# A change to a kernel

A Trainium2 kernel in raw Bass. Each change is traced through the code before it is run; then its result is given, and at the end why.

## The inputs

From the reference program:

~~~python
kernel_name = 'mk_xattn_seq_d1_seqx_r8_5d478d'
_drawn_inputs = setup_inputs
def setup_inputs(seed: int=0):
    np.random.seed(seed)
    _w = jnp.asarray
    def _rec_inputs():
        import jax
        import jax.numpy as jnp
        _rk = jax.random.key(seed)
        x = -0.0002928 + 1 * jax.random.normal(jax.random.fold_in(_rk, 1), (1, 1024, 128), jnp.float32)
        _lenS = 1024 - jax.random.randint(jax.random.fold_in(_rk, 7), (1,), 0, max(1, 1024 // 4) + 1, jnp.int32)
        _lenS2 = 6404 - jax.random.randint(jax.random.fold_in(_rk, 8), (1,), 0, max(1, 6404 // 4) + 1, jnp.int32)
        _ctx_1024P = jax.random.normal(jax.random.fold_in(_rk, 11), (1, 16, 128), jnp.float32)
        _ctx_1024c = jax.random.dirichlet(jax.random.fold_in(_rk, 511), 0.3 * jnp.ones((16,), jnp.float32), (1, 6404))
        _ctx_1024t = jnp.einsum('bsk,bkd->bsd', _ctx_1024c, _ctx_1024P)
        _ctx_1024t = _ctx_1024t * jax.lax.rsqrt(jnp.mean(jnp.square(_ctx_1024t)) + 1e-12) * 0.953939
        ctx_1024 = -1.39393e-06 + 0.999914 * (_ctx_1024t + 0.3 * jax.random.normal(jax.random.fold_in(_rk, 611), (1, 6404, 128), jnp.float32))
        return (x, ctx_1024)
    x, ctx_1024 = _rec_inputs()
    def _L0_xattn_setup():
        import jax, jax.numpy as jnp
        import numpy as np
        N_HEADS, D_MODEL, D_K, D_V = (16, 128, 64, 64)
        B, S = (2, 256)
        key = jax.random.key(seed)
        k = jax.random.split(key, 7)
        s = 1.0 / np.sqrt(D_MODEL)
        return {'input_Q': jax.random.normal(k[0], (B, S, D_MODEL), jnp.float32), 'input_K': jax.random.normal(k[1], (B, S, D_MODEL), jnp.float32), 'input_V': jax.random.normal(k[2], (B, S, D_MODEL), jnp.float32), 'W_Q': jax.random.normal(k[3], (D_MODEL, N_HEADS * D_K), jnp.float32) * s, 'W_K': jax.random.normal(k[4], (D_MODEL, N_HEADS * D_K), jnp.float32) * s, 'W_V': jax.random.normal(k[5], (D_MODEL, N_HEADS * D_V), jnp.float32) * s, 'W_O': jax.random.normal(k[6], (N_HEADS * D_V, D_MODEL), jnp.float32) * s}
    _L0_xattn_all = _L0_xattn_setup()
    _L0_xattn_in = {k: v for k, v in _L0_xattn_all.items() if k in ('W_Q', 'W_K', 'W_V', 'W_O')}
    del _L0_xattn_all
    return {'x': x, 'ctx_1024': ctx_1024, 'L0_xattn_W_Q': _L0_xattn_in['W_Q'], 'L0_xattn_W_K': _L0_xattn_in['W_K'], 'L0_xattn_W_V': _L0_xattn_in['W_V'], 'L0_xattn_W_O': _L0_xattn_in['W_O']}
def setup_inputs(seed=0):
    import zlib
    import numpy as np
    out = dict(_drawn_inputs(seed))
    spreads = {}
    factors = {}
    for name, (base, spread) in spreads.items():
        noise = np.random.default_rng([zlib.crc32(name.encode()), seed]).standard_normal(out[name].shape)
        drawn = base * np.exp(spread * noise) if base else spread * noise
        out[name] = jnp.asarray(drawn.astype(out[name].dtype))
    for name, factor in factors.items():
        out[name] = (out[name] * factor).astype(out[name].dtype)
    return out
~~~

## The kernel

This version passes the check below. Parts that the changes do not touch are left out, as marked.

~~~python
import concourse.bass as bass
from concourse import mybir
from contextlib import ExitStack
F32 = mybir.dt.float32
F32R = mybir.dt.float32r
I32 = mybir.dt.int32
ALU = mybir.AluOpType
ACT = mybir.ActivationFunctionType
AX = mybir.AxisListType
def cross_attention_kernel(nc: bass.Bass, xT: bass.AP, x: bass.AP, ctxT: bass.AP, w_q: bass.AP,
                           w_k: bass.AP, w_v: bass.AP, w_o: bass.AP, out: bass.AP):
    D, NQ = xT.shape
    NK = ctxT.shape[1]
    HD = w_q.shape[1]
    DH = 64
    PAIRS = HD // (2 * DH)
    SCALE = float(DH) ** -0.5
    P = 128
    QH = 512
    NQH = NQ // QH
    QT = NQ // P
    CHUNKS = -(-NK // P)
    LAST_KEYS = NK - (CHUNKS - 1) * P
    BLOCK = 4
    BK = BLOCK * P
    FULL_BLOCKS = NK // BK
    TAIL_KEYS = NK - FULL_BLOCKS * BK
    TAIL_COLS = (CHUNKS - FULL_BLOCKS * BLOCK) * P
    RING = 3
    TAIL_SLOT = RING
    RING_COLS = RING * BK + TAIL_COLS
    LOOP_STEPS = RING * BLOCK
    LOOPS = FULL_BLOCKS // RING - 1
    FIRST_STRAIGHT = 1 + LOOPS * LOOP_STEPS
    assert CHUNKS % RING == 0 and FULL_BLOCKS % RING == 0 and PAIRS % 2 == 0
    EPS = 1e-5
    SUM_MOST, SUM_LEAST = 1e20, 1e-20
    Q_STEPS = [FIRST_STRAIGHT, FIRST_STRAIGHT + 1, FIRST_STRAIGHT + 2, FIRST_STRAIGHT + 4]
    K_NEXT_STEP = BLOCK * FULL_BLOCKS
    INV_PIECES = 4
    INV_STEPS = [FIRST_STRAIGHT + 5, FIRST_STRAIGHT + 6, FIRST_STRAIGHT + 8, FIRST_STRAIGHT + 9]
    LIMIT_STEPS = [FIRST_STRAIGHT + 10, FIRST_STRAIGHT + 12]
    def slot_of(b):
        return TAIL_SLOT if b == FULL_BLOCKS else b % RING
    def straight_uses(last):
        uses = []
        for c in range(CHUNKS):
            if c % BLOCK == 0 and c // BLOCK < FULL_BLOCKS:
                uses.append((c, ("k", c // BLOCK + 1)))
            if not last and c in Q_STEPS:
                uses.append((c, ("q", Q_STEPS.index(c))))
            if not last and c == K_NEXT_STEP:
                uses.append((c, ("k", 0)))
        return uses
    PRO_USES = 5
    PAIR_USES = len(straight_uses(False))
    NEXT_STEP_USE = {last: {c: (n, w) for n, (c, w) in enumerate(straight_uses(last))} for last in (False, True)}
    ctx = ExitStack()
    with ctx:
        def sb(name, shape, dt=F32):
            return ctx.enter_context(nc.sbuf_tensor(name, shape, dt))
        def pb(name, shape):
            return ctx.enter_context(nc.psum_tensor(name, shape, F32))
        def sem(name):
            return ctx.enter_context(nc.semaphore(name))
# ... lines 66 to 70 left out
        wv_sb = sb("wv_sb", [P, 2, 2 * DH])
        ctx_ring = sb("ctx_ring", [P, RING_COLS])
        k_parts = sb("k_parts", [P, 2, RING_COLS], F32R)
        q_parts = sb("q_parts", [P, 2, 2, 2, NQ], F32R)
        probs = sb("probs", [P, max(RING * 2 * NQ, CHUNKS * P)])
        v_ring = sb("v_ring", [P, RING, 2 * DH])
        sums = sb("sums", [P, 2, 2, NQ])
        o_raw = sb("o_raw", [P, NQ])
        inv_sum = sb("inv_sum", [P, NQ])
# ... lines 80 to 104 left out
        p_view = probs[:, 0:RING * 2 * NQ].rearrange("p (s h q) -> p s h q", s=RING, h=2)
        s_ps = pb("s_ps", [P, 2, NQ])
        o_ps = pb("o_ps", [P, NQ])
        kq_ps = pb("kq_ps", [P, QH])
        v_ps = pb("v_ps", [P, QH])
# ... lines 110 to 112 left out
        w_loaded = [sem(f"w_loaded{i}") for i in range(2)]
        ctx_loaded = [sem(f"ctx_loaded{i}") for i in range(RING + 1)]
        consts_ready = sem("consts_ready")
        kq_proj_done = sem("kq_proj_done")
        kq_high_ready = sem("kq_high_ready")
        kq_split = sem("kq_split")
        v_proj_done = sem("v_proj_done")
        v_ready = sem("v_ready")
        scores_ready = sem("scores_ready")
        probs_ready = sem("probs_ready")
        sums_done = sem("sums_done")
        pv_done = sem("pv_done")
        o_raw_ready = sem("o_raw_ready")
# ... lines 126 to 157 left out
        PV_CREDIT, SUM_CREDIT = RING, 2 * RING
        def use(pair, n):
            return PRO_USES + PAIR_USES * pair + n + 1
        def k_use(b, last):
            return [n for n, (_, w) in enumerate(straight_uses(last)) if w == ("k", b)][0]
        def run_pairs(eng, body):
            body(0, 0, True, False)
            with eng.Fori(0, PAIRS // 2 - 1) as i:
                for parity in (1, 0):
                    body(2 * i + (1 if parity else 2), parity, False, False)
            body(PAIRS - 1, 1, False, True)
        def run_steps(eng, step):
            step(0, 0, False)
            with eng.Fori(0, LOOPS) as j:
                for k in range(1, 1 + LOOP_STEPS):
                    step(LOOP_STEPS * j + k, k, True)
            for c in range(FIRST_STRAIGHT, CHUNKS):
                step(c, c, False)
        def cols_of(k, looped):
            b = k // BLOCK
            s = b % RING if looped else slot_of(b)
            return s * BK + (k % BLOCK) * P
        G_CHUNKS_TAIL = CHUNKS - FULL_BLOCKS * BLOCK
        G_BLOCKS = FULL_BLOCKS + 1
        G_TAKES = G_BLOCKS + CHUNKS
        def g_loops(eng, per_pair, per_tile, per_head):
            with eng.Fori(0, PAIRS) as pair:
                per_pair(pair)
                with eng.Fori(0, QT) as t:
                    per_tile(pair, t)
                    for head in range(2):
                        per_head(pair, t, head, 2 * QT * pair + 2 * t + head)
        def g_blocks(eng, body):
            with eng.Fori(0, FULL_BLOCKS) as b:
                body(b, 0)
            body(FULL_BLOCKS, TAIL_SLOT)
        def g_nothing(*_):
            pass
        def if_general(eng, program):
            eng.wait_ge(choice_ready, 1)
            chosen = eng.value_load(use_general[0:1, 0:1], min_val=0, max_val=1)
            with eng.If(chosen > 0):
                program()
        block = ctx.enter_context(nc.Block())
        @block.sync
        def _(sp):
            def load_w(pair, parity):
                cols = bass.ds(pair * 2 * DH, 2 * DH)
                src_q = w_q[:, cols].rearrange("p (h n) -> p h n", h=2)
                for copy in range(2):
                    sp.dma_start(wq_dup[:, parity, :, copy, :], src_q).then_inc(w_loaded[parity], 16)
                sp.dma_start(wk_sb[:, parity, :], w_k[:, cols]).then_inc(w_loaded[parity], 16)
                sp.dma_start(wv_sb[:, parity, :], w_v[:, cols]).then_inc(w_loaded[parity], 16)
            def load_ctx(b, s):
                n = TAIL_KEYS if s == TAIL_SLOT else BK
                sp.dma_start(ctx_ring[:, s * BK:s * BK + n],
                             ctxT[:, bass.ds(b * BK, n)]).then_inc(ctx_loaded[s], 16)
            load_w(0, 0)
            sp.dma_start(xT_sb[:, :], xT).then_inc(x_loaded, 16)
            for b in range(RING):
                load_ctx(b, b)
            load_w(1, 1)
            load_ctx(FULL_BLOCKS, TAIL_SLOT)
            sp.dma_start(x_sb[:, :, :], x.rearrange("(t p) d -> p t d", p=P)).then_inc(xres_loaded, 16)
            sp.dma_start(wo_sb[:, :, :], w_o.rearrange("(t p) d -> p t d", p=P)).then_inc(xres_loaded, 16)
            def rest_of_pair(pair, loop_eng):
                with loop_eng.Fori(1, FULL_BLOCKS // RING) as j:
                    for s in range(RING):
                        sp.wait_ge(v_proj_done, CHUNKS * pair + BLOCK * RING * j + (BLOCK * (s - RING) + BLOCK))
                        load_ctx(RING * j + s, s)
            rest_of_pair(0, sp)
            with sp.Fori(0, PAIRS // 2 - 1) as i:
                for parity in (1, 0):
                    pair = 2 * i + (1 if parity else 2)
                    for b in range(RING):
                        sp.wait_ge(v_proj_done, CHUNKS * pair - CHUNKS + BLOCK * (b + FULL_BLOCKS - RING + 1))
                        load_ctx(b, b)
                    sp.wait_ge(v_proj_done, CHUNKS * pair)
                    load_w(pair + 1, 1 - parity)
                    load_ctx(FULL_BLOCKS, TAIL_SLOT)
                    rest_of_pair(pair, sp)
            for b in range(RING):
                sp.wait_ge(v_proj_done, CHUNKS * (PAIRS - 2) + BLOCK * (b + FULL_BLOCKS - RING + 1))
                load_ctx(b, b)
            sp.wait_ge(v_proj_done, CHUNKS * (PAIRS - 1))
            load_ctx(FULL_BLOCKS, TAIL_SLOT)
            rest_of_pair(PAIRS - 1, sp)
            def general():
                def load_weights(pair):
                    sp.wait_ge(g_taken, G_TAKES * 2 * QT * pair + 1)
                    for n, w in enumerate((w_q, w_k, w_v)):
                        sp.dma_start(g_w[:, n, :], w[:, bass.ds(pair * 2 * DH, 2 * DH)]).then_inc(g_w_loaded, 16)
                def load_blocks(pair, t, head, n):
                    for taken, step in ((0, 1), (G_BLOCKS, BLOCK)):
                        with sp.Fori(0, FULL_BLOCKS) as b:
                            sp.wait_ge(g_taken, G_TAKES * n + b * step + taken + 1)
                            sp.dma_start(ctx_ring[:, 0:BK], ctxT[:, bass.ds(b * BK, BK)]).then_inc(g_ctx_loaded, 16)
                g_loops(sp, load_weights, g_nothing, load_blocks)
# ... lines 256 to 279 left out
        def _(pe):
            pe.sem_inc(pv_done, PV_CREDIT)
            def project_k(b_slot, parity, uses_before, first_use=False):
                n = TAIL_COLS if b_slot == TAIL_SLOT else BK
                pe.wait_ge(kq_split, uses_before)
                nc.tensor.matmul(kq_ps[:, 0:n], wk_sb[:, parity, :], ctx_ring[:, b_slot * BK:b_slot * BK + n],
                                 start=True, stop=True).then_inc(kq_proj_done, 1)
            def project_q(n, parity, uses_before):
                head, h = n // NQH, n % NQH
                if uses_before is not None:
                    pe.wait_ge(kq_split, uses_before)
                nc.tensor.matmul(kq_ps[:, :], wq_dup[:, parity, head, :, :].rearrange("p c n -> p (c n)"),
                                 xT_sb[:, h * QH:(h + 1) * QH], start=True, stop=True).then_inc(kq_proj_done, 1)
            def project_v(cols, parity, before):
                if before is not None:
                    pe.wait_ge(v_ready, before)
                nc.tensor.matmul(v_ps[:, 0:2 * DH], ctx_ring[:, cols:cols + P], wv_sb[:, parity, :],
                                 start=True, stop=True).then_inc(v_proj_done, 1)
            def scores(cols, parity, exps_before):
                for head in range(2):
                    if exps_before is not None:
                        pe.wait_ge(probs_ready, exps_before + head + 1)
                    for h in range(NQH):
                        q = slice(h * QH, (h + 1) * QH)
                        for part in range(2):
                            last = nc.tensor.matmul(s_ps[:, head, q], k_parts[:, head, cols:cols + P],
                                                    q_parts[:, parity, head, part, q],
                                                    start=(part == 0), stop=(part == 1))
                    last.then_inc(scores_ready, 1)
            def pv(p_slot, start, stop):
                for h in range(NQH):
                    q = slice(h * QH, (h + 1) * QH)
                    for head in range(2):
                        rows = slice(head * DH, (head + 1) * DH)
                        last = nc.tensor.matmul(o_ps[rows, q], v_ring[:, p_slot, rows], p_view[:, p_slot, head, q],
                                                start=start, stop=stop)
                last.then_inc(pv_done, 1)
            pe.wait_ge(w_loaded[0], 64)
            pe.wait_ge(x_loaded, 16)
            for n in range(4):
                project_q(n, 0, n if n else None)
            pe.wait_ge(ctx_loaded[0], 16)
            project_k(0, 0, 4)
            project_v(0, 0, None)
            pe.wait_ge(kq_split, PRO_USES)
            scores(0, 0, None)
            def pair_body(pair, parity, first, last):
                step_uses = NEXT_STEP_USE[last]
                g0 = CHUNKS * pair
                if not first:
                    pe.wait_ge(den_taken, NQH * pair)
                def step(c, k, looped):
                    following = k + 1
                    at_end = not looped and following == CHUNKS
                    g = g0 + c
                    if at_end:
                        if not last:
                            pe.wait_ge(kq_split, use(pair, PAIR_USES - 1))
                            scores(0, 1 - parity, 2 * g)
                    else:
                        if following % BLOCK == 0:
                            if looped:
                                pe.wait_ge(kq_split, use(pair, 0) + (c - k) // BLOCK + (k + 1) // BLOCK - 1)
                            else:
                                pe.wait_ge(kq_split, use(pair, k_use(following // BLOCK, last)))
                        scores(cols_of(following, looped), parity, 2 * g)
                    if looped and k % BLOCK == 0:
                        s = (k // BLOCK + 1) % RING
                        loops_before = (c - k) // LOOP_STEPS
                        pe.wait_ge(ctx_loaded[s], (loops_before + (k // BLOCK + 1) // RING + 1
                                                   + pair * (FULL_BLOCKS // RING)) * 16)
                        project_k(s, parity, use(pair, 0) + (c - k) // BLOCK + k // BLOCK - 1)
                    if not looped and c in step_uses:
                        n, (what, b) = step_uses[c]
                        if what == "q":
                            if b == 0:
                                pe.wait_ge(w_loaded[1 - parity], w_need(pair, parity, first))
                            project_q(b, 1 - parity, use(pair, n) - 1)
                        elif b == 0:
                            pe.wait_ge(ctx_loaded[0], (pair + 1) * (16 * (FULL_BLOCKS // RING)) + 16)
                            project_k(0, 1 - parity, use(pair, n) - 1)
                        else:
                            s = slot_of(b)
                            if s == TAIL_SLOT:
                                if first:
                                    pe.wait_ge(consts_ready, 2)
                                pe.wait_ge(ctx_loaded[s], pair * 16 + 16)
                            else:
                                pe.wait_ge(ctx_loaded[s], pair * (16 * (FULL_BLOCKS // RING)) + 16 * (b // RING + 1))
                            project_k(s, parity, use(pair, n) - 1)
                    if at_end:
                        if not last:
                            project_v(0, 1 - parity, g + 1)
                    else:
                        project_v(cols_of(following, looped), parity, g + 1)
                    if not looped and k == 0 and not first:
                        pe.wait_ge(o_raw_ready, NQH * pair)
                    pe.wait_ge(v_ready, g + 1)
                    if at_end and last:
                        pe.wait_ge(probs_ready, 2 * g + 2)
                    pv(k % RING, not looped and k == 0, at_end)
                run_steps(pe, step)
                pe.wait_ge(sums_done, 2 * (g0 + CHUNKS) + SUM_CREDIT)
                if first:
                    pe.wait_ge(consts_ready, 2)
                for h in range(NQH):
                    if h == 0:
                        pe.wait_ge(kq_split, use(pair, len(straight_uses(last)) - 1))
                    else:
                        pe.wait_ge(v_ready, g0 + CHUNKS + (0 if last else 1))
                    for head in range(2):
                        rows = slice(head * DH, (head + 1) * DH)
                        last_mm = nc.tensor.matmul(den_ps[h][rows, :], ones[:, :],
                                                   sums[:, parity, head, h * QH:(h + 1) * QH], start=True, stop=True)
                    last_mm.then_inc(den_done, 1)
            def w_need(pair, parity, first):
                return 64 if first else 32 * pair + (32 + 64 if parity else 64)
            run_pairs(pe, pair_body)
            pe.wait_ge(exact_ready, 1)
            nc.tensor.matmul(s_ps[0:1, 0, 0:1], exact[:, :], ones[:, 0:1], start=True, stop=True).then_inc(exact_counted, 1)
            def general():
                pe.wait_ge(identity_ready, 2)
                def queries(pair, t):
                    pe.wait_ge(g_w_loaded, 48 * pair + 48)
                    pe.wait_ge(g_taken, G_TAKES * 2 * QT * pair + G_TAKES * 2 * t + 1)
                    nc.tensor.matmul(kq_ps[:, 0:P], g_w[:, 0, :], xT_sb[:, bass.ds(t * P, P)],
                                     start=True, stop=True).then_inc(g_q_done, 1)
# ... lines 407 to 448 left out
        def _(act):
            def high_k(slot):
                n = TAIL_COLS if slot == TAIL_SLOT else BK
                cols = slice(slot * BK, slot * BK + n)
                nc.scalar.activation(k_parts[0:DH, 0, cols], kq_ps[0:DH, 0:n], ACT.Copy)
                nc.scalar.activation(k_parts[DH:P, 1, cols], kq_ps[DH:P, 0:n], ACT.Copy).then_inc(kq_high_ready, 1)
            def high_q(n, parity):
                head, h = n // NQH, n % NQH
                nc.scalar.activation(q_parts[:, parity, head, 0, h * QH:(h + 1) * QH], kq_ps[:, :],
                                     ACT.Copy).then_inc(kq_high_ready, 1)
            def exps(g, p_slot):
                act.wait_ge(pv_done, g + (PV_CREDIT - RING + 1))
                act.wait_ge(sums_done, 2 * g + (SUM_CREDIT - 2 * RING + 2))
                for head in range(2):
                    act.wait_ge(scores_ready, 2 * g + head + 1)
                    nc.scalar.activation(p_view[:, p_slot, head, :], s_ps[:, head, :], ACT.Exp,
                                         scale=SCALE).then_inc(probs_ready, 1)
            for n in range(4):
                act.wait_ge(kq_proj_done, n + 1)
                high_q(n, 0)
            act.wait_ge(kq_proj_done, PRO_USES)
            high_k(0)
            exps(0, 0)
            def pair_body(pair, parity, first, last):
                g0 = CHUNKS * pair
                step_uses = NEXT_STEP_USE[last]
                def step(c, k, looped):
                    at_end = not looped and k + 1 == CHUNKS
                    if not (at_end and last):
                        exps(g0 + c + 1, (k + 1) % RING)
                    if looped and k % BLOCK == 0:
                        act.wait_ge(kq_proj_done, use(pair, 0) + (c - k) // BLOCK + k // BLOCK)
                        high_k((k // BLOCK + 1) % RING)
                    if not looped and c in step_uses:
                        n, (what, b) = step_uses[c]
                        act.wait_ge(kq_proj_done, use(pair, n))
                        if what == "q":
                            high_q(b, 1 - parity)
                        else:
                            high_k(slot_of(b))
                run_steps(act, step)
                act.wait_ge(pv_done, g0 + CHUNKS + PV_CREDIT)
                for h in range(NQH):
                    if not first:
                        act.wait_ge(norm_done, NQH * (pair - 1) + h + 1)
                    nc.scalar.activation(o_raw[:, h * QH:(h + 1) * QH], o_ps[:, h * QH:(h + 1) * QH],
                                         ACT.Copy).then_inc(o_raw_ready, 1)
            run_pairs(act, pair_body)
            def general():
                def head_of_tile(pair, t, head, n):
                    def copy_k(b, slot):
                        cols = TAIL_COLS if slot == TAIL_SLOT else BK
                        act.wait_ge(g_k_done, G_BLOCKS * n + b + 1)
                        nc.scalar.activation(g_k[:, 0:cols], kq_ps[:, 0:cols], ACT.Copy).then_inc(g_k_ready, 1)
                    g_blocks(act, copy_k)
                    act.wait_ge(g_row_step, 5 * n + 2)
                    nc.scalar.activation(g_row[:, 0:NK], g_row[:, 0:NK], ACT.Exp, bias=g_bias[:, 0:1], scale=SCALE,
                                         accum_out=g_sum[:, 0:1]).then_inc(g_exp_done, 1)
                    def copy_vp(b, slot):
                        for m in range(G_CHUNKS_TAIL if slot == TAIL_SLOT else BLOCK):
                            act.wait_ge(g_vp_done, CHUNKS * n + BLOCK * b + m + 1)
                            nc.scalar.activation(g_v[:, :], v_ps[:, 0:2 * DH], ACT.Copy)
                            nc.scalar.activation(g_pT[:, :], kq_ps[:, 0:P], ACT.Copy).then_inc(g_vp_ready, 1)
                    g_blocks(act, copy_vp)
                g_loops(act, g_nothing, g_nothing, head_of_tile)
# ... lines 514 to 517 left out
        def _(dve):
            dve.sem_inc(sums_done, SUM_CREDIT)
            def low_k(slot):
                n = TAIL_COLS if slot == TAIL_SLOT else BK
                cols = slice(slot * BK, slot * BK + n)
                nc.vector.tensor_tensor(out=k_parts[DH:P, 0, cols], in0=kq_ps[0:DH, 0:n],
                                        in1=k_parts[0:DH, 0, cols].bitcast(F32), op=ALU.subtract)
                nc.vector.tensor_tensor(out=k_parts[0:DH, 1, cols], in0=kq_ps[DH:P, 0:n],
                                        in1=k_parts[DH:P, 1, cols].bitcast(F32), op=ALU.subtract).then_inc(kq_split, 1)
            def low_q(n, parity):
                head, h = n // NQH, n % NQH
                q = slice(h * QH, (h + 1) * QH)
                nc.vector.tensor_tensor(out=q_parts[:, parity, head, 1, q], in0=kq_ps[:, :],
                                        in1=q_parts[:, parity, head, 0, q].bitcast(F32),
                                        op=ALU.subtract).then_inc(kq_split, 1)
            def take_v(g, slot):
                dve.wait_ge(v_proj_done, g + 1)
                dve.wait_ge(pv_done, g + (PV_CREDIT - RING + 1))
                nc.vector.tensor_copy(v_ring[:, slot, :], v_ps[:, 0:2 * DH]).then_inc(v_ready, 1)
            def add_sums(g, p_slot, parity, new, rows):
                for head in range(2):
                    dve.wait_ge(probs_ready, 2 * g + head + 1)
                    if new:
                        nc.vector.tensor_copy(sums[:, parity, head, :], p_view[:, p_slot, head, :]).then_inc(sums_done, 1)
                    else:
                        dve.wait_ge(sums_done, 2 * g + head + (SUM_CREDIT - 1))
                        nc.vector.tensor_tensor(out=sums[0:rows, parity, head, :], in0=sums[0:rows, parity, head, :],
                                                in1=p_view[0:rows, p_slot, head, :], op=ALU.add).then_inc(sums_done, 1)
            def invert_sums(pair, n):
                w = NQ // INV_PIECES
                dve.wait_ge(den_taken, NQH * pair + n * NQH // INV_PIECES + 1)
                nc.vector.reciprocal(inv_sum[:, n * w:(n + 1) * w], inv_sum[:, n * w:(n + 1) * w]).then_inc(inv_ready, 1)
            def find_limit(pair, n):
                dve.wait_ge(inv_ready, INV_PIECES * pair + INV_PIECES)
                nc.vector.tensor_reduce(out=limits[:, n, bass.ds(pair, 1)], in_=inv_sum[:, :], axis=AX.X,
                                        op=(ALU.max, ALU.min)[n]).then_inc(limits_done, 1)
            for n in range(4):
                dve.wait_ge(kq_high_ready, n + 1)
                low_q(n, 0)
            dve.wait_ge(kq_high_ready, PRO_USES)
            low_k(0)
            take_v(0, 0)
            add_sums(0, 0, 0, True, P)
            def pair_body(pair, parity, first, last):
                g0 = CHUNKS * pair
                step_uses = NEXT_STEP_USE[last]
                def step(c, k, looped):
                    at_end = not looped and k + 1 == CHUNKS
                    g = g0 + c + 1
                    if not (at_end and last):
                        take_v(g, (k + 1) % RING)
                        if at_end:
                            add_sums(g, 0, 1 - parity, True, P)
                        else:
                            add_sums(g, (k + 1) % RING, parity, False,
                                     LAST_KEYS if not looped and k + 2 == CHUNKS else P)
                    if looped and k % BLOCK == 0:
                        dve.wait_ge(kq_high_ready, use(pair, 0) + (c - k) // BLOCK + k // BLOCK)
                        low_k((k // BLOCK + 1) % RING)
                    if not looped and c in step_uses:
                        n, (what, b) = step_uses[c]
                        dve.wait_ge(kq_high_ready, use(pair, n))
                        if what == "q":
                            low_q(b, 1 - parity)
                        else:
                            low_k(slot_of(b))
                    if not first and not looped and c in INV_STEPS:
                        invert_sums(pair - 1, INV_STEPS.index(c))
                    if not first and not looped and c in LIMIT_STEPS:
                        find_limit(pair - 1, LIMIT_STEPS.index(c))
                run_steps(dve, step)
                for h in range(NQH):
                    dve.wait_ge(den_done, NQH * pair + h + 1)
                    if not first:
                        dve.wait_ge(norm_done, NQH * (pair - 1) + h + 1)
                        dve.wait_ge(limits_done, 2 * pair)
                    nc.vector.tensor_copy(inv_sum[:, h * QH:(h + 1) * QH], den_ps[h][:, :]).then_inc(den_taken, 1)
                if last:
                    for n in range(INV_PIECES):
                        invert_sums(pair, n)
                    for n in range(2):
                        find_limit(pair, n)
# ... lines 600 to 618 left out
                def queries(pair, t):
                    dve.wait_ge(g_q_done, QT * pair + t + 1)
                    nc.vector.tensor_copy(g_q[:, :], kq_ps[:, 0:P]).then_inc(g_q_ready, 1)
                def head_of_tile(pair, t, head, n):
                    rows = slice(head * DH, (head + 1) * DH)
                    def take_scores(b, slot):
                        cols = TAIL_KEYS if slot == TAIL_SLOT else BK
                        dve.wait_ge(g_s_done, G_BLOCKS * n + b + 1)
                        nc.vector.tensor_copy(g_row[:, bass.ds(b * BK, cols)], s_ps[:, 0, 0:cols]).then_inc(g_taken, 1)
# ... lines 628 to 677 left out
def kernel(**inputs):
# ... lines 679 to 694 left out
    args = [nc.dram_tensor(n, a.shape, mb.dt.from_np(a.dtype), kind="ExternalInput").ap() for n, a in arrays.items()]
    out = nc.dram_tensor("out_0", x.shape, mb.dt.from_np(x.dtype), kind="ExternalOutput").ap()
# ... lines 697 to 700 left out
~~~

## The check

Each version is built for the chip and then run in the instruction-level simulator with its race detector on. The run must end, and the outputs must be finite and agree with the reference within bounds. A version can fail by a data race, a semaphore race, a deadlock, NaN or inf, wrong values, a read of memory that it has not written, or a refusal by the build. The simulator fills memory that was never written with NaN and refuses most reads of bytes that still belong to an earlier tile. The race detector takes semaphore waits and drains, with what follows from them, as order. Queue order serves between TensorE's matmuls and transposes, except in the row-tile case below; on another engine it does not order a compute instruction's write after an earlier compute instruction's read, whatever the distance. It also counts as data races, when nothing orders them, two engines on one PSUM bank and 32-partition quadrant, reads included; two matmuls from different row tiles of one tiling mode into one bank and quadrant; and two Pool instructions in which different Q7 cores both read or both write the same 16 partitions, the cores being counted from each operand's start partition. A wait on an engine's compute instruction covers its earlier compute instructions. Most reads of SBUF or PSUM bytes last written under another tensor's name are refused, padding included.

## Change 1, to the kernel above

~~~diff
--- before.py
+++ after.py
@@ -29,32 +29,33 @@
     RING = 3
     TAIL_SLOT = RING
     RING_COLS = RING * BK + TAIL_COLS
-    LOOP_STEPS = RING * BLOCK
+    LOOP_CHUNKS = RING * BLOCK
     LOOPS = FULL_BLOCKS // RING - 1
-    FIRST_STRAIGHT = 1 + LOOPS * LOOP_STEPS
+    FIRST_STRAIGHT = 1 + LOOPS * LOOP_CHUNKS
+    V_GROUPS = (CHUNKS + 1) // 2
     assert CHUNKS % RING == 0 and FULL_BLOCKS % RING == 0 and PAIRS % 2 == 0
+    assert CHUNKS % 2 == 1 and V_GROUPS % 2 == 0 and LOOP_CHUNKS % 4 == 0
     EPS = 1e-5
     SUM_MOST, SUM_LEAST = 1e20, 1e-20
-    Q_STEPS = [FIRST_STRAIGHT, FIRST_STRAIGHT + 1, FIRST_STRAIGHT + 2, FIRST_STRAIGHT + 4]
-    K_NEXT_STEP = BLOCK * FULL_BLOCKS
+    def straight_uses(last):
+        c = FIRST_STRAIGHT
+        uses = {(0, "mid"): ("k", 1), (c + 2, "mid"): ("k", FULL_BLOCKS - 1), (c + 6, "mid"): ("k", FULL_BLOCKS)}
+        if not last:
+            uses.update({(c, "mid"): ("q", 0), (c, "end"): ("q", 1), (c + 4, "mid"): ("q", 2),
+                         (c + 8, "mid"): ("q", 3), (c + 10, "mid"): ("k", 0)})
+        return uses
     INV_PIECES = 4
-    INV_STEPS = [FIRST_STRAIGHT + 5, FIRST_STRAIGHT + 6, FIRST_STRAIGHT + 8, FIRST_STRAIGHT + 9]
-    LIMIT_STEPS = [FIRST_STRAIGHT + 10, FIRST_STRAIGHT + 12]
+    INV_STEPS = [FIRST_STRAIGHT + 2 + 2 * n for n in range(INV_PIECES)]
+    LIMIT_STEPS = [INV_STEPS[-1] + 2, INV_STEPS[-1] + 4]
     def slot_of(b):
         return TAIL_SLOT if b == FULL_BLOCKS else b % RING
-    def straight_uses(last):
-        uses = []
-        for c in range(CHUNKS):
-            if c % BLOCK == 0 and c // BLOCK < FULL_BLOCKS:
-                uses.append((c, ("k", c // BLOCK + 1)))
-            if not last and c in Q_STEPS:
-                uses.append((c, ("q", Q_STEPS.index(c))))
-            if not last and c == K_NEXT_STEP:
-                uses.append((c, ("k", 0)))
-        return uses
+    LOOP_USES = LOOPS * RING
+    def numbered(last):
+        ordered = sorted(straight_uses(last), key=lambda at: (at[0], at[1] == "end"))
+        return {at: (n + (LOOP_USES if n else 0), *straight_uses(last)[at]) for n, at in enumerate(ordered)}
+    STRAIGHT_USES = {last: numbered(last) for last in (False, True)}
     PRO_USES = 5
-    PAIR_USES = len(straight_uses(False))
-    NEXT_STEP_USE = {last: {c: (n, w) for n, (c, w) in enumerate(straight_uses(last))} for last in (False, True)}
+    PAIR_USES = len(straight_uses(False)) + LOOP_USES
     ctx = ExitStack()
     with ctx:
         def sb(name, shape, dt=F32):
@@ -73,7 +74,7 @@
         k_parts = sb("k_parts", [P, 2, RING_COLS], F32R)
         q_parts = sb("q_parts", [P, 2, 2, 2, NQ], F32R)
         probs = sb("probs", [P, max(RING * 2 * NQ, CHUNKS * P)])
-        v_ring = sb("v_ring", [P, RING, 2 * DH])
+        v_ring = sb("v_ring", [P, 2, 2, 2 * DH])
         sums = sb("sums", [P, 2, 2, NQ])
         o_raw = sb("o_raw", [P, NQ])
         inv_sum = sb("inv_sum", [P, NQ])
@@ -159,7 +160,13 @@
         def use(pair, n):
             return PRO_USES + PAIR_USES * pair + n + 1
         def k_use(b, last):
-            return [n for n, (_, w) in enumerate(straight_uses(last)) if w == ("k", b)][0]
+            if 1 < b <= LOOP_USES + 1:
+                return b - 1
+            return [n for n, what, m in STRAIGHT_USES[last].values() if (what, m) == ("k", b)][0]
+        def groups(pair, n):
+            return V_GROUPS * pair + n + 2
+        def v_place(k):
+            return (1, 1) if k in (0, CHUNKS) else (k // 2 % 2, k % 2)
         def run_pairs(eng, body):
             body(0, 0, True, False)
             with eng.Fori(0, PAIRS // 2 - 1) as i:
@@ -169,10 +176,20 @@
         def run_steps(eng, step):
             step(0, 0, False)
             with eng.Fori(0, LOOPS) as j:
-                for k in range(1, 1 + LOOP_STEPS):
-                    step(LOOP_STEPS * j + k, k, True)
-            for c in range(FIRST_STRAIGHT, CHUNKS):
+                for k in range(1, 1 + LOOP_CHUNKS, 2):
+                    step(LOOP_CHUNKS * j + k, k, True)
+            for c in range(FIRST_STRAIGHT, CHUNKS, 2):
                 step(c, c, False)
+        def chunks_of(c, k):
+            return [(c + 1, k + 1)] if k == 0 else [(c + 1, k + 1), (c + 2, k + 2)]
+        def use_in(pair, c, k, looped, place, last):
+            if looped:
+                if place == "mid" and (k + 1) % BLOCK == 0:
+                    n = (k + 1) // BLOCK
+                    return use(pair, 0) + (c - k) // BLOCK + n, "k", None, (n + 1) % RING
+            elif (c, place) in STRAIGHT_USES[last]:
+                n, what, b = STRAIGHT_USES[last][c, place]
+                return use(pair, n), what, b, slot_of(b)
         def cols_of(k, looped):
             b = k // BLOCK
             s = b % RING if looped else slot_of(b)
@@ -223,23 +240,23 @@
             def rest_of_pair(pair, loop_eng):
                 with loop_eng.Fori(1, FULL_BLOCKS // RING) as j:
                     for s in range(RING):
-                        sp.wait_ge(v_proj_done, CHUNKS * pair + BLOCK * RING * j + (BLOCK * (s - RING) + BLOCK))
+                        sp.wait_ge(v_proj_done, groups(pair, LOOP_CHUNKS // 2 * j + (BLOCK // 2 * (s - RING + 1) - 1)))
                         load_ctx(RING * j + s, s)
             rest_of_pair(0, sp)
             with sp.Fori(0, PAIRS // 2 - 1) as i:
                 for parity in (1, 0):
                     pair = 2 * i + (1 if parity else 2)
                     for b in range(RING):
-                        sp.wait_ge(v_proj_done, CHUNKS * pair - CHUNKS + BLOCK * (b + FULL_BLOCKS - RING + 1))
+                        sp.wait_ge(v_proj_done, groups(pair - 1, BLOCK // 2 * (b + FULL_BLOCKS - RING + 1) - 1))
                         load_ctx(b, b)
-                    sp.wait_ge(v_proj_done, CHUNKS * pair)
+                    sp.wait_ge(v_proj_done, groups(pair - 1, V_GROUPS - 1))
                     load_w(pair + 1, 1 - parity)
                     load_ctx(FULL_BLOCKS, TAIL_SLOT)
                     rest_of_pair(pair, sp)
             for b in range(RING):
-                sp.wait_ge(v_proj_done, CHUNKS * (PAIRS - 2) + BLOCK * (b + FULL_BLOCKS - RING + 1))
+                sp.wait_ge(v_proj_done, groups(PAIRS - 2, BLOCK // 2 * (b + FULL_BLOCKS - RING + 1) - 1))
                 load_ctx(b, b)
-            sp.wait_ge(v_proj_done, CHUNKS * (PAIRS - 1))
+            sp.wait_ge(v_proj_done, groups(PAIRS - 2, V_GROUPS - 1))
             load_ctx(FULL_BLOCKS, TAIL_SLOT)
             rest_of_pair(PAIRS - 1, sp)
             def general():
@@ -290,11 +307,9 @@
                     pe.wait_ge(kq_split, uses_before)
                 nc.tensor.matmul(kq_ps[:, :], wq_dup[:, parity, head, :, :].rearrange("p c n -> p (c n)"),
                                  xT_sb[:, h * QH:(h + 1) * QH], start=True, stop=True).then_inc(kq_proj_done, 1)
-            def project_v(cols, parity, before):
-                if before is not None:
-                    pe.wait_ge(v_ready, before)
-                nc.tensor.matmul(v_ps[:, 0:2 * DH], ctx_ring[:, cols:cols + P], wv_sb[:, parity, :],
-                                 start=True, stop=True).then_inc(v_proj_done, 1)
+            def project_v(pos, cols, parity):
+                return nc.tensor.matmul(v_ps[:, pos * P:(pos + 1) * P], ctx_ring[:, cols:cols + P],
+                                        wv_sb[:, parity, :], start=True, stop=True)
             def scores(cols, parity, exps_before):
                 for head in range(2):
                     if exps_before is not None:
@@ -306,12 +321,12 @@
                                                     q_parts[:, parity, head, part, q],
                                                     start=(part == 0), stop=(part == 1))
                     last.then_inc(scores_ready, 1)
-            def pv(p_slot, start, stop):
+            def pv(p_slot, v_at, start, stop):
                 for h in range(NQH):
                     q = slice(h * QH, (h + 1) * QH)
                     for head in range(2):
                         rows = slice(head * DH, (head + 1) * DH)
-                        last = nc.tensor.matmul(o_ps[rows, q], v_ring[:, p_slot, rows], p_view[:, p_slot, head, q],
+                        last = nc.tensor.matmul(o_ps[rows, q], v_ring[:, v_at[0], v_at[1], rows], p_view[:, p_slot, head, q],
                                                 start=start, stop=stop)
                 last.then_inc(pv_done, 1)
             pe.wait_ge(w_loaded[0], 64)
@@ -320,73 +335,81 @@
                 project_q(n, 0, n if n else None)
             pe.wait_ge(ctx_loaded[0], 16)
             project_k(0, 0, 4)
-            project_v(0, 0, None)
+            project_v(v_place(0)[1], 0, 0).then_inc(v_proj_done, 1)
             pe.wait_ge(kq_split, PRO_USES)
             scores(0, 0, None)
             def pair_body(pair, parity, first, last):
-                step_uses = NEXT_STEP_USE[last]
                 g0 = CHUNKS * pair
                 if not first:
                     pe.wait_ge(den_taken, NQH * pair)
-                def step(c, k, looped):
-                    following = k + 1
-                    at_end = not looped and following == CHUNKS
-                    g = g0 + c
-                    if at_end:
+                def chunk_scores(c, k, looped):
+                    if k == CHUNKS and not looped:
                         if not last:
                             pe.wait_ge(kq_split, use(pair, PAIR_USES - 1))
-                            scores(0, 1 - parity, 2 * g)
+                            scores(0, 1 - parity, 2 * (g0 + c - 1))
+                        return
+                    if k % BLOCK == 0:
+                        if looped:
+                            pe.wait_ge(kq_split, use(pair, 0) + (c - k) // BLOCK + k // BLOCK - 1)
+                        else:
+                            pe.wait_ge(kq_split, use(pair, k_use(k // BLOCK, last)))
+                    scores(cols_of(k, looped), parity, 2 * (g0 + c - 1))
+                def projection(c, k, looped, place):
+                    found = use_in(pair, c, k, looped, place, last)
+                    if found is None:
+                        return
+                    count, what, b, s = found
+                    if what == "q":
+                        if b == 0:
+                            pe.wait_ge(w_loaded[1 - parity], w_need(pair, parity, first))
+                        project_q(b, 1 - parity, count - 1)
+                        return
+                    turns = FULL_BLOCKS // RING
+                    if looped:
+                        pe.wait_ge(ctx_loaded[s], (turns * pair + (c - k) // LOOP_CHUNKS
+                                                   + ((k + 1) // BLOCK + 1) // RING + 1) * 16)
+                    elif s == TAIL_SLOT:
+                        pe.wait_ge(ctx_loaded[s], pair * 16 + 16)
+                        if first:
+                            pe.wait_ge(consts_ready, 2)
                     else:
-                        if following % BLOCK == 0:
-                            if looped:
-                                pe.wait_ge(kq_split, use(pair, 0) + (c - k) // BLOCK + (k + 1) // BLOCK - 1)
-                            else:
-                                pe.wait_ge(kq_split, use(pair, k_use(following // BLOCK, last)))
-                        scores(cols_of(following, looped), parity, 2 * g)
-                    if looped and k % BLOCK == 0:
-                        s = (k // BLOCK + 1) % RING
-                        loops_before = (c - k) // LOOP_STEPS
-                        pe.wait_ge(ctx_loaded[s], (loops_before + (k // BLOCK + 1) // RING + 1
-                                                   + pair * (FULL_BLOCKS // RING)) * 16)
-                        project_k(s, parity, use(pair, 0) + (c - k) // BLOCK + k // BLOCK - 1)
-                    if not looped and c in step_uses:
-                        n, (what, b) = step_uses[c]
-                        if what == "q":
-                            if b == 0:
-                                pe.wait_ge(w_loaded[1 - parity], w_need(pair, parity, first))
-                            project_q(b, 1 - parity, use(pair, n) - 1)
-                        elif b == 0:
-                            pe.wait_ge(ctx_loaded[0], (pair + 1) * (16 * (FULL_BLOCKS // RING)) + 16)
-                            project_k(0, 1 - parity, use(pair, n) - 1)
+                        pe.wait_ge(ctx_loaded[s], pair * (16 * turns) + 16 * (b // RING + 1 if b else turns + 1))
+                    project_k(s, 1 - parity if b == 0 else parity, count - 1)
+                def step(c, k, looped):
+                    todo = chunks_of(c, k)
+                    chunk_scores(*todo[0], looped)
+                    projection(c, k, looped, "mid")
+                    for following, n in todo:
+                        if n == CHUNKS and not looped:
+                            if not last:
+                                group = project_v(v_place(0)[1], 0, 1 - parity)
                         else:
-                            s = slot_of(b)
-                            if s == TAIL_SLOT:
-                                if first:
-                                    pe.wait_ge(consts_ready, 2)
-                                pe.wait_ge(ctx_loaded[s], pair * 16 + 16)
-                            else:
-                                pe.wait_ge(ctx_loaded[s], pair * (16 * (FULL_BLOCKS // RING)) + 16 * (b // RING + 1))
-                            project_k(s, parity, use(pair, n) - 1)
-                    if at_end:
-                        if not last:
-                            project_v(0, 1 - parity, g + 1)
+                            group = project_v(v_place(n)[1], cols_of(n, looped), parity)
+                    group.then_inc(v_proj_done, 1)
+                    if len(todo) > 1:
+                        chunk_scores(*todo[1], looped)
+                    if k == 0 and not looped and not first:
+                        pe.wait_ge(o_raw_ready, NQH * pair)
+                    if k == 0:
+                        pe.wait_ge(v_ready, groups(pair, -1))
+                        pv(0, v_place(0), True, False)
                     else:
-                        project_v(cols_of(following, looped), parity, g + 1)
-                    if not looped and k == 0 and not first:
-                        pe.wait_ge(o_raw_ready, NQH * pair)
-                    pe.wait_ge(v_ready, g + 1)
-                    if at_end and last:
-                        pe.wait_ge(probs_ready, 2 * g + 2)
-                    pv(k % RING, not looped and k == 0, at_end)
+                        pv(k % RING, v_place(k), False, False)
+                        pe.wait_ge(v_ready, groups(pair, 0) + (c + 1) // 2)
+                        ends = not looped and k + 2 == CHUNKS
+                        if ends and last:
+                            pe.wait_ge(probs_ready, 2 * (g0 + CHUNKS))
+                        pv((k + 1) % RING, v_place(k + 1), False, ends)
+                    projection(c, k, looped, "end")
                 run_steps(pe, step)
                 pe.wait_ge(sums_done, 2 * (g0 + CHUNKS) + SUM_CREDIT)
                 if first:
                     pe.wait_ge(consts_ready, 2)
                 for h in range(NQH):
                     if h == 0:
-                        pe.wait_ge(kq_split, use(pair, len(straight_uses(last)) - 1))
+                        pe.wait_ge(kq_split, use(pair, LOOP_USES + len(straight_uses(last)) - 1))
                     else:
-                        pe.wait_ge(v_ready, g0 + CHUNKS + (0 if last else 1))
+                        pe.wait_ge(v_ready, groups(pair, V_GROUPS - 1))
                     for head in range(2):
                         rows = slice(head * DH, (head + 1) * DH)
                         last_mm = nc.tensor.matmul(den_ps[h][rows, :], ones[:, :],
@@ -471,21 +494,22 @@
             exps(0, 0)
             def pair_body(pair, parity, first, last):
                 g0 = CHUNKS * pair
-                step_uses = NEXT_STEP_USE[last]
-                def step(c, k, looped):
-                    at_end = not looped and k + 1 == CHUNKS
-                    if not (at_end and last):
-                        exps(g0 + c + 1, (k + 1) % RING)
-                    if looped and k % BLOCK == 0:
-                        act.wait_ge(kq_proj_done, use(pair, 0) + (c - k) // BLOCK + k // BLOCK)
-                        high_k((k // BLOCK + 1) % RING)
-                    if not looped and c in step_uses:
-                        n, (what, b) = step_uses[c]
-                        act.wait_ge(kq_proj_done, use(pair, n))
+                def high_halves(c, k, looped, place):
+                    found = use_in(pair, c, k, looped, place, last)
+                    if found is not None:
+                        count, what, b, s = found
+                        act.wait_ge(kq_proj_done, count)
                         if what == "q":
                             high_q(b, 1 - parity)
                         else:
-                            high_k(slot_of(b))
+                            high_k(s)
+                def step(c, k, looped):
+                    for n, (chunk, m) in enumerate(chunks_of(c, k)):
+                        if not (last and not looped and m == CHUNKS):
+                            exps(g0 + chunk, m % RING)
+                        if n == 0:
+                            high_halves(c, k, looped, "mid")
+                    high_halves(c, k, looped, "end")
                 run_steps(act, step)
                 act.wait_ge(pv_done, g0 + CHUNKS + PV_CREDIT)
                 for h in range(NQH):
@@ -530,10 +554,12 @@
                 nc.vector.tensor_tensor(out=q_parts[:, parity, head, 1, q], in0=kq_ps[:, :],
                                         in1=q_parts[:, parity, head, 0, q].bitcast(F32),
                                         op=ALU.subtract).then_inc(kq_split, 1)
-            def take_v(g, slot):
-                dve.wait_ge(v_proj_done, g + 1)
-                dve.wait_ge(pv_done, g + (PV_CREDIT - RING + 1))
-                nc.vector.tensor_copy(v_ring[:, slot, :], v_ps[:, 0:2 * DH]).then_inc(v_ready, 1)
+            def take_v(count, place, n, pv_before):
+                dve.wait_ge(v_proj_done, count)
+                dve.wait_ge(pv_done, pv_before + PV_CREDIT)
+                group, pos = place
+                nc.vector.tensor_copy(v_ring[:, group, pos:pos + n, :].rearrange("p n d -> p (n d)"),
+                                      v_ps[:, pos * P:(pos + n) * P]).then_inc(v_ready, 1)
             def add_sums(g, p_slot, parity, new, rows):
                 for head in range(2):
                     dve.wait_ge(probs_ready, 2 * g + head + 1)
@@ -556,31 +582,36 @@
                 low_q(n, 0)
             dve.wait_ge(kq_high_ready, PRO_USES)
             low_k(0)
-            take_v(0, 0)
+            take_v(1, v_place(0), 1, 0)
             add_sums(0, 0, 0, True, P)
             def pair_body(pair, parity, first, last):
                 g0 = CHUNKS * pair
-                step_uses = NEXT_STEP_USE[last]
-                def step(c, k, looped):
-                    at_end = not looped and k + 1 == CHUNKS
-                    g = g0 + c + 1
-                    if not (at_end and last):
-                        take_v(g, (k + 1) % RING)
-                        if at_end:
-                            add_sums(g, 0, 1 - parity, True, P)
-                        else:
-                            add_sums(g, (k + 1) % RING, parity, False,
-                                     LAST_KEYS if not looped and k + 2 == CHUNKS else P)
-                    if looped and k % BLOCK == 0:
-                        dve.wait_ge(kq_high_ready, use(pair, 0) + (c - k) // BLOCK + k // BLOCK)
-                        low_k((k // BLOCK + 1) % RING)
-                    if not looped and c in step_uses:
-                        n, (what, b) = step_uses[c]
-                        dve.wait_ge(kq_high_ready, use(pair, n))
+                def low_halves(c, k, looped, place):
+                    found = use_in(pair, c, k, looped, place, last)
+                    if found is not None:
+                        count, what, b, s = found
+                        dve.wait_ge(kq_high_ready, count)
                         if what == "q":
                             low_q(b, 1 - parity)
                         else:
-                            low_k(slot_of(b))
+                            low_k(s)
+                def step(c, k, looped):
+                    todo = chunks_of(c, k)
+                    if k == 0:
+                        take_v(groups(pair, 0), v_place(1), 1, g0)
+                    else:
+                        alone = last and not looped and k + 2 == CHUNKS
+                        take_v(groups(pair, 0) + (c + 1) // 2, v_place(k + 1), 1 if alone else 2, g0 + c)
+                    for n, (chunk, m) in enumerate(todo):
+                        if not looped and m == CHUNKS:
+                            if not last:
+                                add_sums(g0 + chunk, 0, 1 - parity, True, P)
+                        else:
+                            add_sums(g0 + chunk, m % RING, parity, False,
+                                     LAST_KEYS if not looped and m + 1 == CHUNKS else P)
+                        if n == 0:
+                            low_halves(c, k, looped, "mid")
+                    low_halves(c, k, looped, "end")
                     if not first and not looped and c in INV_STEPS:
                         invert_sums(pair - 1, INV_STEPS.index(c))
                     if not first and not looped and c in LIMIT_STEPS:
~~~

### Trace

1. Hunks in order.
 - Constants: steps now stride two chunks; `V_GROUPS`, `straight_uses`, `numbered`, `k_use`, `INV_STEPS` and `LIMIT_STEPS` are rewritten.
 - `v_ring` becomes [P, 2, 2, 128], two groups of two chunks.
 - Helpers `groups`, `v_place`, `chunks_of`, `use_in` are new; `run_steps` strides 2.
 - SP: thresholds on `v_proj_done` are recounted in groups.
 - PE: `project_v` loses its `v_ready` wait and gets a column position in `v_ps`; `pv` takes a place in `v_ring`; `step` and the tail waits change.
 - ACT: `step` does two `exps` around the "mid" use.
 - DVE: `take_v` copies one or two chunks; `step` is re-ordered.

2. Numbers. NK = 6404 gives CHUNKS 51, LAST_KEYS 4, FULL_BLOCKS 12, TAIL_COLS 384, LOOPS 3, FIRST_STRAIGHT 37, V_GROUPS 26, PAIRS 8. The new assert holds: 51 is odd, 26 even, 12 % 4 = 0. Straight steps are 37, 39, ..., 49, so INV_STEPS 39, 41, 43, 45 and LIMIT_STEPS 47, 49 are all visited.

3. Are the uses of `kq_ps` numbered alike on the three engines? Non-last: k1 is 0, loop uses 1 to 9, then q0 10, q1 11, k11 12, q2 13, k12 14, q3 15, k0 16. PAIR_USES is 8 + 9 = 17. In a loop trip k = 3, 7, 11 give n = 1, 2, 3, so use 3j + n projects block 3j + n + 1 into slot (n+1) % 3. `chunk_scores` at chunk 4 waits for use 0 and at chunk 12 for use 2, projected at k = 7. The last pair has uses 0, 1 to 9, 10, 11, and the denominator waits on 9 + 3 - 1 = 11. The numbering agrees.

4. Are `v_proj_done` counts right? The prologue gives 1. Each pair gives step 0 one, 18 in the loop and 7 in the straight part: 26. `groups(pair, 0)` = 26p + 2 is step 0's count; c = 49 gives 26p + 27, equal to `groups(pair + 1, -1)`. SP for j = 1, s = 0 waits on index 6 - 4 - 1 = 1, whose chunks 2 and 3 end block 0. Correct.

5. Does `v_ring` get overwritten too early? Chunks c+1, c+2 replace c-3, c-2, and `take_v` waits `pv_before + PV_CREDIT` with g0 + c, meaning pv of c-1 finished. For c = 49 chunk 50 goes to (1,0) and the next pair's chunk 0 to (1,1), one contiguous copy. Step 0's place (0,1) last held chunk 49, and g0 covers that. The line `dve.wait_ge(pv_done, pv_before + PV_CREDIT)` closes it.

6. Do two projections into one `v_ps` bank spoil each other? Both have `start=True`; the Trainium skill's page on PSUM says this clears the written-bits of the bank, not the data. Each is a one-matmul group, so the first one's columns stay.

7. Who protects `v_ps` now that `project_v` has no wait? In the earlier code it ran `pe.wait_ge(v_ready, before)` first. In the new code a steady step ends with `pe.wait_ge(v_ready, groups(pair, 0) + (c + 1) // 2)`, so the next step's projection, for c = 3 onward, follows the copy of the preceding group. The first steps need running by hand.

8. Pair 0, prologue and step 0. PE: `project_v(v_place(0)[1], 0, 0)` writes `v_ps` columns 128 to 255 (position 1), and `v_proj_done` is 1. Then `pe.wait_ge(kq_split, PRO_USES)` (5) and `scores(0, 0, None)`. Step 0: `chunk_scores(1, 1)` waits `probs_ready` 1 and 2; `projection` waits `ctx_loaded[1]` and `kq_split` 6 - 1 = 5; then `project_v` for chunk 1 at `v_place(1)` = (0, 1): position 1 again, the same bytes. The wait `pe.wait_ge(v_ready, groups(pair, -1))`, value 1, comes only after that matmul.

9. Does anything else put DVE's `take_v(1, v_place(0), 1, 0)` before it? DVE's order is `low_k(0)`, which brings `kq_split` to 5, then `take_v`. So `kq_split` 5 covers only work before the copy. `probs_ready` 1 and 2 come from ACT's `exps(0, 0)`, whose waits are `pv_done` 1 and `sums_done` 2, both met by the credits 3 and 6. The initial load of `ctx_loaded[1]` has no wait. No chain passes through `v_ready` 1. The read of `v_ps` by VectorE and the write by TensorE on the same bank and partitions are unordered.

10. Step 1, any pair. DVE's step 0 copies chunk 1 to `v_ring` (0,1), giving `v_ready` 26p + 2. PE in step 1 runs `project_v` for chunks 2 and 3 into positions 0 and 1, then `pv(1, v_place(1), False, False)`, and only afterwards waits for 26p + 3. Step 0 waited only for 26p + 1. Could scores close it? Those of chunk 3 wait on exps of chunk 2, which need sums of chunk -1 only; in pair 0 the credit meets it. `kq_split` 6, which follows the copy on DVE, is awaited only at chunk 4, in step 3. So both the overwriting of `v_ps` and the read of `v_ring` chunk 1 lack order.

11. Could a hang come first? PE's step c projects V before any wait on DVE's step c; `take_v` needs pv of c-1, issued in step c-2. ACT's exps of c+2 needs pv and sums of c-1, earlier also. The "end" q1 projection waits for q0's low half, which DVE does between its two sums. SP waits on index 19 for block 0 of the next pair, before step 47 needs it. No cycle appears. The left-out general path parts decide nothing here.

12. Weighing: steps 8 to 10 hold on every schedule as missing order, although the copies probably run early enough for values to look right. The first met is VectorE's copy of chunk 0 from `v_ps` against TensorE's chunk 1 projection into the same bank. The forecast is a data race reported in pair 0.

Verdict before the run: it fails with a data race (chance of passing: 6 in 100).

### Result

The version failed with a data race.

~~~text
PsumBankConflict: PSUM bank conflict (core 0): PE WRITE(v_ps) and the earlier DVE READ(v_ps) both use PSUM bank 7, partitions 0-31, and nothing orders them: the earlier instruction is DVE instruction #7 and engine PE is only synchronized with DVE instructions through #6.
Prior Instruction I-5788 : DVE TensorCopy wait:S[pv_done]>=3 out=[dt.float32@v_ring_set+384:[[512, 128], [1, 128]]] in=[dt.float32@v_ps_set+128:[[512, 128], [1, 128]]]  update:S[v_ready]++1
Current Instruction I-619 :  PE Matmult out=[dt.float32@v_ps_set+128:[[512, 128], [1, 128]]] in=[dt.float32@wv_sb_set:[[256, 128], [1, 128]], dt.float32@ctx_ring_set+128:[[1920, 128], [1, 128]]] start_tensor_calc=True stop_tensor_calc=True tile_size=(128, 128) tile_position=(0, 0)  update:S[v_proj_done]++1
~~~

## Trying a fix

Steps 8 to 10 of the trace found this. I-5788 is the prologue's `take_v(1, v_place(0), 1, 0)`, I-619 step 0's matmul from `ctx_ring` column 128. A repair must put each projection behind the preceding copy: `v_ready` 26p + 1 in step 0, 26p + 2 in step 1, which also orders `pv(1, v_place(1), False, False)`.

~~~diff
--- before.py
+++ after.py
@@ -380,4 +380,5 @@
                     chunk_scores(*todo[0], looped)
                     projection(c, k, looped, "mid")
+                    pe.wait_ge(v_ready, groups(pair, -1) + (c + 1) // 2)
                     for following, n in todo:
                         if n == CHUNKS and not looped:
~~~

The wait asks for 26p + 1 at c = 0, 26p + 2 at c = 1 and 26p + 3 at c = 3, always the copy before the one this step feeds. From step 3 on it repeats a wait already made. No hang should follow: DVE's `take_v` of step 0 needs only `v_proj_done` from step 0 and earlier `pv` work, and precedes that step's sums. The remaining risk is a second fault behind the first in the reworked projections or left-out lines. Chance of passing: 88 in 100.

The patched version passed the check.

The run confirms that the fault reported in pair 0 is gone; the patched version was not run on a chip. The added `pe.wait_ge` is real order, a cure. It adds order only in step 0 of pair 0 and in step 1 of each pair, where the shared bank demands it; step 0 of a later pair repeats the wait of the pair before. The later `pe.wait_ge(v_ready, groups(pair, -1))` under `if k == 0` is now redundant and could go. Step 1's part of the wait was not tested alone.

## Why change 1 failed

The deciding rule stands in the check: two engines on one PSUM bank and 32-partition quadrant need order between them, reads included. Before the change, `project_v`'s own `pe.wait_ge(v_ready, before)` gave it.

On a chip the results could be wrong too: the bytes may be overwritten before the copy. If the two accesses overlap in time, the Trainium skill's PSUM page says that they raise a collision error and that the read can return wrong data.

The trace in hindsight. The forecast was right. Steps 8 and 9 decided it, naming the very pair of instructions. Step 9 leaves `scores_ready` out of the waits of `exps(0, 0)`, but TensorE itself increments that, so the finding stands. Step 10's second fault, in step 1, is not reported by the message; in the patched version the same wait covers it, with 26p + 1 + 1 at c = 1. Step 5's rule that chunks c+1, c+2 replace c-3, c-2 is false at the start of a pair, because chunk 0 lies at (1,1): in step 1 chunk 3 replaces chunk 0, which is c-1, and chunk 2 replaces chunk 50 of the pair before. In step 3 chunk 4 replaces chunk 48 of the pair before. The wait that step 5 quotes covers these too, since it follows the pv of c-1. The pass also bears out steps 3 and 4, the conclusion of step 5, and step 11, on use numbering, `v_ring` reuse and deadlock, for the simulator only.

To carry over. When a helper loses its wait because a later wait in the steady loop seems to cover it, run by hand the prologue and every step that comes before that wait takes hold, and check that a wait, or a chain of waits, puts the earlier copy before the matmul that writes the same PSUM bank and quadrant.
